# A change to a kernel

A Trainium2 kernel in Tile for eight cores. Each change is traced through the code before it is run; then its result is given, and at the end why.

## The inputs

From the reference program:

~~~python
kernel_name = 'mk_seq_postln_d2_jaxref_r8_e1020f'
~~~

The reference program's inputs, by name, type and shape, before any split over the cores:

~~~text
L0_attn_x: bfloat16 [16, 512, 128]
L0_attn_k1: bfloat16 [16, 128]
L0_attn_k2: bfloat16 [16, 128]
L0_attn_k3: bfloat16 [16, 128]
L0_attn_a1: bfloat16 [16, 64, 1]
L0_attn_a2: bfloat16 [16, 64, 1]
L0_attn_b1: bfloat16 [16, 64, 1]
L0_attn_b2: bfloat16 [16, 64, 1]
L0_attn_c: bfloat16 [16, 64, 1]
L0_attn_value_weight: bfloat16 [16, 128, 64]
L0_attn_output_weight: bfloat16 [16, 128, 64]
L0_ffn_Wr: bfloat16 [128, 8]
L0_ffn_br: bfloat16 [8]
L0_ffn_W1: bfloat16 [8, 128, 256]
L0_ffn_b1: bfloat16 [8, 256]
L0_ffn_W2: bfloat16 [8, 256, 128]
L0_ffn_b2: bfloat16 [8, 128]
L1_attn_Wqkv: bfloat16 [384, 128]
L1_attn_Wout: bfloat16 [128, 128]
L1_attn_Wpos: bfloat16 [16, 4]
L1_attn_coeffs: bfloat16 [4, 101]
L1_ffn_gate_w: bfloat16 [8, 128]
L1_ffn_shared_gate: bfloat16 [256, 128]
L1_ffn_shared_up: bfloat16 [256, 128]
L1_ffn_shared_down: bfloat16 [128, 256]
L1_ffn_r_gate: bfloat16 [8, 256, 128]
L1_ffn_r_up: bfloat16 [8, 256, 128]
L1_ffn_r_down: bfloat16 [8, 128, 256]
~~~

## The kernel

This version passes the check below.

~~~python
import numpy as np
import concourse.bass as bass
from concourse import mybir
BF = mybir.dt.bfloat16
FH = mybir.dt.float16
F32 = mybir.dt.float32
ACT = mybir.ActivationFunctionType
OP = mybir.AluOpType
AX = mybir.AxisListType
def input_shard_spec():
    c8 = ("core_a", "core_b", "hbm")
    return {
        "L0_attn_x": (c8, None, None),
        "L0_attn_a1": (c8, None, None),
        "L0_attn_a2": (c8, None, None),
        "L0_attn_b1": (c8, None, None),
        "L0_attn_b2": (c8, None, None),
        "L0_attn_c": (c8, None, None),
    }
def _pos_matrix():
    proto = np.linspace(0.0, 1.0, 64).astype(np.float32)
    d = np.abs(np.arange(-511, 513))
    d[-1] = 511
    rel = d.astype(np.float32) / np.float32(511)
    idx = np.clip(np.round(rel * np.float32(63)).astype(np.int64), 0, 63)
    m = np.zeros((64, 1024), np.float32)
    for t in range(64):
        k = idx - t
        m[t] = np.where(k >= 0, proto[np.maximum(k, 0)], 0.0)
    return m.astype(np.float16)
def kernel(tc, ins, outs):
    nc = tc.nc
    out = outs[0]
    V, S, G, T, Q = nc.vector, nc.scalar, nc.gpsimd, nc.tensor, nc.sync
    with (
        tc.manual_schedule(engines={mybir.EngineType.SP}),
        tc.sbuf_pool(name="cst", bufs=1) as cst,
        tc.sbuf_pool(name="wrk", bufs=2) as wrk,
        tc.psum_pool(name="ps", bufs=2) as ps,
        tc.tile_pool(name="dr", bufs=1, space=bass.MemoryType.DRAM) as drp,
    ):
        def const(shape, dt, name):
            return cst.tile(shape, dt, name=name, tag=name)
        def work(shape, dt, name, bufs=2):
            return wrk.tile(shape, dt, name=name, tag=name, bufs=bufs)
        def pw(shape, dt, name):
            return ps.tile(shape, dt, name=name, tag="w", bufs=2)
        def pq(shape, dt, name):
            return ps.tile(shape, dt, name=name, tag="qk", bufs=2)
        def py(shape, dt, name):
            return ps.tile(shape, dt, name=name, tag="y", bufs=1)
        def pv(shape, dt, name):
            return ps.tile(shape, dt, name=name, tag="pv", bufs=1)
        class Stream:
            def __init__(self, name, big, y):
                self.n, self.big, self.y = name, big, y
                self.p = pq if big else pw
            def w(self, shape, dt, name, bufs=1):
                return wrk.tile(shape, dt, name=name, tag=name + self.n, bufs=bufs)
        ident = const([128, 128], BF, "ident")
        G.memset(ident[:], 1.0)
        G.affine_select(out=ident[:], in_=ident[:], pattern=[[-1, 128]], compare_op=OP.is_equal, fill=0.0, base=0, channel_multiplier=1)
        iotf = wrk.tile([128, 512], F32, name="iotf", tag="th", bufs=2)
        G.iota(iotf[:], [[1, 512]], base=0, channel_multiplier=0, allow_small_or_imprecise_dtypes=True)
        tri = const([128, 512], BF, "tri")
        G.memset(tri[:], 1.0)
        G.affine_select(out=tri[:], in_=tri[:], pattern=[[1, 512]], compare_op=OP.is_ge, fill=0.0, base=0, channel_multiplier=-1)
        identh = const([128, 128], FH, "identh")
        V.tensor_copy(identh[:], ident[:])
        identf = const([128, 128], F32, "identf")
        V.tensor_copy(identf[:], ident[:])
        ones1 = const([128, 128], BF, "ones1")
        V.memset(ones1[:], 1.0)
        iw = const([128, 4, 8], F32, "iw")
        G.iota(iw[:], [[0, 4], [-1, 8]], base=8, channel_multiplier=0, allow_small_or_imprecise_dtypes=True)
        pcol = const([128, 1], F32, "pcol")
        G.iota(pcol[:], [[0, 1]], base=8, channel_multiplier=-1, allow_small_or_imprecise_dtypes=True)
        mhalf = const([128, 4], F32, "mhalf")
        V.memset(mhalf[:], -0.5)
        rm = const([128, 16], F32, "rm")
        V.tensor_reduce(rm[:], ident[:].rearrange("p (h d) -> p h d", h=16), AX.X, OP.add)
        xin = ins["L0_attn_x"]
        xb = [const([128, 4, 128], BF, f"x{b}") for b in range(2)]
        sraw = const([5, 128], BF, "sraw")
        for i, n in enumerate(("a1", "b1", "a2", "b2", "c")):
            Q.dma_start(out=sraw[i : i + 1, :], in_=ins["L0_attn_" + n].rearrange("h p o -> o (h p)"))
        Q.dma_start(out=xb[0][:], in_=xin[0].rearrange("(t p) w -> p t w", p=128))
        kraw = const([48, 128], BF, "kraw")
        for i in range(3):
            S.dma_start(out=kraw[16 * i : 16 * i + 16, :], in_=ins[f"L0_attn_k{i + 1}"][:, :])
        warm = const([128, 1], F32, "warm")
        V.memset(warm[:], 0.0)
        S.activation(warm[:], warm[:], ACT.Sin)
        vw = const([128, 16, 64], BF, "vw")
        Q.dma_start(out=vw[:], in_=ins["L0_attn_value_weight"].rearrange("h w a -> w h a"))
        Q.dma_start(out=xb[1][:], in_=xin[1].rearrange("(t p) w -> p t w", p=128))
        owr = wrk.tile([128, 16, 64], BF, name="owr", tag="sl", bufs=2)
        Q.dma_start(out=owr[:], in_=ins["L0_attn_output_weight"].rearrange("h w a -> w h a"))
        cf = const([4, 64], BF, "cf")
        G.dma_start(out=cf[:], in_=ins["L1_attn_coeffs"][:, 0:64])
        wpT = const([4, 16], BF, "wpT")
        G.dma_start(out=wpT[:], in_=ins["L1_attn_Wpos"].rearrange("h f -> f h"), allow_slow_non_contiguous=True)
        posm = nc.inline_tensor(_pos_matrix())
        pm = wrk.tile([64, 1024], FH, name="pm", tag="th", bufs=2)
        G.dma_start(out=pm[:], in_=posm[:, :])
        wr = const([128, 8], BF, "wr")
        G.dma_start(out=wr[:], in_=ins["L0_ffn_Wr"][:, :])
        br = const([1, 8], BF, "br")
        G.dma_start(out=br[:], in_=ins["L0_ffn_br"][None, :])
        b1p = const([128, 256], BF, "b1p")
        V.memset(b1p[:], 0.0)
        b1r = b1p[0:8]
        G.dma_start(out=b1r, in_=ins["L0_ffn_b1"][:, :])
        b2 = const([128, 128], BF, "b2")
        V.memset(b2[:], 0.0)
        G.dma_start(out=b2[0:8, :], in_=ins["L0_ffn_b2"][:, :])
        w1 = const([128, 8, 128, 2], BF, "w1")
        w2 = const([128, 8, 2, 128], BF, "w2")
        wqr = const([128, 3, 128], BF, "wqr")
        wor = const([128, 128], BF, "wor")
        gwr = const([8, 128], BF, "gwr")
        graw = const([128, 9, 2, 128], BF, "graw")
        uraw = const([128, 9, 2, 128], BF, "uraw")
        draw = const([128, 9, 128, 2], BF, "draw")
        def load_w():
            Q.dma_start(out=w1[:], in_=ins["L0_ffn_W1"].rearrange("e d (p c) -> d e p c", c=2))
            Q.dma_start(out=w2[:], in_=ins["L0_ffn_W2"].rearrange("e (p c) d -> p e c d", c=2))
            Q.dma_start(out=wqr[:], in_=ins["L1_attn_Wqkv"].rearrange("(k p) d -> p k d", p=128))
            Q.dma_start(out=wor[:], in_=ins["L1_attn_Wout"][:, :])
            Q.dma_start(out=gwr[:], in_=ins["L1_ffn_gate_w"][:, :])
        def load_ffn1():
            Q.dma_start(out=graw[:, 0:8], in_=ins["L1_ffn_r_gate"].rearrange("e (p c) h -> p e c h", c=2))
            Q.dma_start(out=graw[:, 8], in_=ins["L1_ffn_shared_gate"].rearrange("(p c) h -> p c h", c=2))
            Q.dma_start(out=uraw[:, 0:8], in_=ins["L1_ffn_r_up"].rearrange("e (p c) h -> p e c h", c=2))
            Q.dma_start(out=uraw[:, 8], in_=ins["L1_ffn_shared_up"].rearrange("(p c) h -> p c h", c=2))
            Q.dma_start(out=draw[:, 0:8], in_=ins["L1_ffn_r_down"].rearrange("e h (p c) -> h e p c", c=2))
            Q.dma_start(out=draw[:, 8], in_=ins["L1_ffn_shared_down"].rearrange("h (p c) -> h p c", c=2))
        def evac(dst, src, eng):
            if eng is S:
                S.copy(dst, src)
            else:
                eng.tensor_copy(dst, src)
        def transposes(dst, srcs, ncol, eng=V, scale=None):
            n = len(srcs)
            for i in range(0, n, 4):
                m = min(4, n - i)
                p = pw([128, 4, ncol], BF, "tps")
                for j in range(m):
                    T.transpose(p[:, j, :], srcs[i + j], ident[0:ncol, 0:ncol])
                if scale is not None:
                    S.activation(dst[:, i : i + m, :], p[:, 0:m, :], ACT.Copy, scale=scale)
                else:
                    evac(dst[:, i : i + m, :], p[:, 0:m, :], eng)
                yield
        kT = const([128, 48], BF, "kT")
        for _ in transposes(kT[:].rearrange("p (o k) -> p o k", o=1), [kraw[:]], 48):
            pass
        owT = const([128, 8, 128], BF, "owT")
        def prep_ow():
            v = wrk.tile([128, 64, 16], BF, name="owp", tag="sl", bufs=2)
            G.tensor_copy(v[:], owr[:].rearrange("w h a -> w a h"))
            yield from transposes(owT, [v[:, 8 * k : 8 * k + 8, :].rearrange("p a h -> p (a h)") for k in range(8)], 128, S)
        eb = const([128, 16, 896], BF, "eb")
        fdr = drp.tile([16, 1024], BF, name="fdr")
        def prep_pos():
            wps = pw([64, 16], F32, "wps")
            T.matmul(wps[:], lhsT=cf[:], rhs=wpT[:], start=True, stop=True)
            wc = const([64, 16], FH, "wc")
            V.tensor_copy(wc[:], wps[:])
            fsb = wrk.tile([16, 1024], BF, name="fsb", tag="hr", bufs=1)
            for i in range(2):
                fps = pw([16, 512], F32, "fps")
                T.matmul(fps[:], lhsT=wc[:], rhs=pm[:, 512 * i : 512 * i + 512], start=True, stop=True)
                S.activation(fsb[:, 512 * i : 512 * i + 512], fps[:], ACT.Exp)
            Q.dma_start(out=fdr[:], in_=fsb[:])
        def load_eb():
            for h in range(16):
                a = fdr[h, 0:1023]
                src = bass.AP(a.tensor, a.offset, [[1, 128], [1, 896]])
                Q.dma_start(out=eb[:, h, :], in_=src)
        wT = const([128, 4, 128], BF, "wT")
        gwT = const([128, 8], BF, "gwT")
        def prep_attn1():
            p = pw([128, 4, 128], BF, "tps")
            for j in range(3):
                T.transpose(p[:, j, :], wqr[:, j, :], ident[:])
            T.transpose(p[:, 3, :], wor[:], ident[:])
            S.copy(wT[:], p[:])
            p2 = pw([128, 8], BF, "gwp")
            T.transpose(p2[:], gwr[:], ident[0:8, 0:8])
            S.copy(gwT[:], p2[:])
            yield
        gT = const([128, 18, 128], BF, "gT")
        uT = const([128, 18, 128], BF, "uT")
        dT = const([128, 18, 128], BF, "dT")
        def prep_ffn1():
            yield from transposes(gT, [graw[:, i // 2, i % 2, :] for i in range(18)], 128, S)
            yield from transposes(uT, [uraw[:, i // 2, i % 2, :] for i in range(18)], 128, S)
            yield from transposes(dT, [draw[:, i // 2, :, i % 2] for i in range(18)], 128, scale=0.5)
        def layernorm(c, s, o, nt, eng):
            st = c.w([128, 4, 6], F32, "st")
            mv = c.w([128, 4, 2], F32, "mv")
            rs = c.w([128, 4], F32, "rs")
            nm = c.w([128, 4], F32, "nm")
            for t in range(nt):
                V.bn_stats(st[:, t, :], s[:, t, :])
            for t in range(nt):
                V.bn_aggr(mv[:, t, :], st[:, t, :])
            ve = c.w([128, 4], F32, "ve")
            V.tensor_scalar(ve[:, 0:nt], mv[:, 0:nt, 1], 1e-5, None, OP.add)
            G.tensor_tensor(rs[:, 0:nt], ve[:, 0:nt], mhalf[:, 0:nt], OP.pow)
            if S in eng:
                V.scalar_tensor_tensor(nm[:, 0:nt], mv[:, 0:nt, 0], -1.0, rs[:, 0:nt], OP.mult, OP.mult)
            for t in range(nt):
                e = eng[t % len(eng)]
                if e is S:
                    S.activation(o[:, t, :], s[:, t, :], ACT.Identity, scale=rs[:, t : t + 1], bias=nm[:, t : t + 1])
                else:
                    e.tensor_scalar(o[:, t, :], s[:, t, :], mv[:, t, 0:1], rs[:, t : t + 1], OP.subtract, OP.mult)
        def transpose_x(c, dst, src, idn, dt, nt=4, eng=V):
            p = c.p([128, 4, 128], dt, "xtp")
            for t in range(nt):
                T.transpose(p[:, t, :], src[:, t, :], idn[:])
            evac(dst[:, 0 : 128 * nt].rearrange("p (t n) -> p t n", t=nt), p[:, 0:nt, :], eng)
        def xt_tile(c, name, dt):
            return wrk.tile([128, 512], dt, name=name, tag="xT" + c.n, bufs=2)
        vst = [wrk.tile([128, 4, 64, 16], BF, name=f"vs{b}", tag=("xm", "msk")[b], bufs=1) for b in range(2)]
        vs = [[vst[b][:, t] for t in range(4)] for b in range(2)]
        x0T = [const([128, 512], BF, f"x0T{b}") for b in range(2)]
        x2T = [const([128, 512], FH, f"x2T{b}") for b in range(2)]
        zs = [const([128, 4, 48], F32, f"zs{b}") for b in range(2)]
        def l0x(c, b):
            xT = x0T[b]
            transpose_x(c, xT, xb[b], ident, BF, eng=V if b == 0 else S)
            yield
            z = c.p([128, 4, 48], F32, "z")
            for t in range(4):
                T.matmul(z[:, t, :], lhsT=xT[:, 128 * t : 128 * t + 128], rhs=kT[:], start=True, stop=True)
            V.tensor_copy(zs[b][:, :, 0:16], z[:, :, 0:16])
            V.tensor_scalar(zs[b][:, :, 16:48], z[:, :, 16:48], 20.0, -20.0, OP.min, OP.max)
            yield
        def l0v(c, b):
            xT = x0T[b]
            nh = 16 if c.big else 8
            for t in range(4):
                for h0 in range(0, 16, nh):
                    p = c.p([128, nh, 64], F32, "vp")
                    for h in range(h0, h0 + nh, 8):
                        T.matmul(p[:, h - h0 : h - h0 + 8, :], lhsT=xT[:, 128 * t : 128 * t + 128], rhs=vw[:, h : h + 8, :], start=True, stop=True)
                    evac(vs[b][t][:, :, h0 : h0 + nh], p[:].rearrange("p h a -> p a h"), V if (t % 2 and b == 0) else S)
                    yield
        def l0b(c, b, x1):
            z = zs[b]
            if b == 0:
                V.tensor_copy(p1[:], gv[:, 0])
                V.tensor_scalar(p2c[:], gv[:, 1], 20.0, -20.0, OP.min, OP.max)
            zc = work([128, 2, 4, 16], F32, "zc")
            V.tensor_tensor(zc[:, 0], z[:, :, 0:16], p1[:].rearrange("p t r h -> p t (r h)"), OP.add)
            V.tensor_scalar(zc[:, 0], zc[:, 0], 20.0, -20.0, OP.min, OP.max)
            V.tensor_tensor(zc[:, 1], z[:, :, 16:32], z[:, :, 32:48], OP.subtract)
            V.tensor_tensor(zc[:, 1], zc[:, 1], p2c[:].rearrange("p t r h -> p t (r h)"), OP.subtract)
            cr = work([128, 2, 4, 16], BF, "cr")
            S.activation(cr[:], zc[:], ACT.Exp)
            yield
            den = c.p([128, 4, 16], F32, "den")
            for t in range(4):
                for u in range(t):
                    T.matmul(den[:, t, :], lhsT=ones1[:], rhs=cr[:, 0, u, :], start=(u == 0), stop=False)
                T.matmul(den[:, t, :], lhsT=tri[:, 0:128], rhs=cr[:, 0, t, :], start=(t == 0), stop=False)
                T.matmul(den[:, t, :], lhsT=ident[:], rhs=cr[:, 1, t, :], start=False, stop=True)
            cva = wrk.tile([128, 4, 64, 16], BF, name="cv", tag="every", bufs=1)
            cv, rv = [], []
            for t in range(4):
                c1 = cva[:, t]
                r1 = wrk.tile([128, 64, 16], BF, name=f"rv{t}", tag=("th", "sl")[t % 2], bufs=2)
                V.tensor_tensor(c1, vs[b][t], cr[:, 0, t : t + 1, :].to_broadcast([128, 64, 16]), OP.mult)
                re = G if (b == 1 and t % 2 == 1) else V
                re.tensor_tensor(r1[:], vs[b][t], cr[:, 1, t : t + 1, :].to_broadcast([128, 64, 16]), OP.mult)
                cv.append(c1)
                rv.append(r1)
                if t == 0:
                    rd = work([128, 4, 16], F32, "rd")
                    V.reciprocal(rd[:], den[:])
                    rdr = work([128, 4, 8, 16], F32, "rdr", bufs=1)
                    V.tensor_copy(rdr[:], rd[:].unsqueeze(2).to_broadcast([128, 4, 8, 16]))
                    rdp = c.p([128, 512], F32, "rdp")
                    for u in range(4):
                        T.matmul(rdp[:, 128 * u : 128 * u + 128], lhsT=rdr[:, u].rearrange("p a h -> p (a h)"), rhs=identf[:], start=True, stop=True)
                    rden = work([128, 512], F32, "rden", bufs=1)
                    S.copy(rden[:], rdp[:])
                yield
            y = c.y([128, 4, 128], F32, "y0")
            for t in range(4):
                T.matmul(y[:, t, :], lhsT=x0T[b][:, 128 * t : 128 * t + 128], rhs=ident[:], start=(t == 0), stop=False, skip_group_check=True)
            nk = 2 if c.big else 1
            for k in range(0, 8, nk):
                p = c.p([128, nk, 512], F32, "cum")
                for j in range(nk):
                    for t in range(4):
                        T.matmul(p[:, j, 128 * t : 512], lhsT=cv[t][:, 8 * (k + j) : 8 * (k + j) + 8, :], rhs=tri[:, 0 : 512 - 128 * t],
                                 start=(t == 0), stop=False, skip_group_check=True)
                    for t in range(4):
                        T.matmul(p[:, j, 128 * t : 128 * t + 128], lhsT=rv[t][:, 8 * (k + j) : 8 * (k + j) + 8, :], rhs=ident[:],
                                 start=False, stop=(t == 3), skip_group_check=True)
                o = work([128, 2, 512], BF, "o0", bufs=3)
                V.tensor_tensor(o[:, 0:nk], p[:, 0:nk], rden[:].unsqueeze(1).to_broadcast([128, nk, 512]), OP.mult)
                for j in range(nk):
                    for t in range(4):
                        T.matmul(y[:, t, :], lhsT=o[:, j, 128 * t : 128 * t + 128], rhs=owT[:, k + j, :],
                                 start=False, stop=(k + j == 7), skip_group_check=True)
                yield
            layernorm(c, y, x1, 4, [V] if b == 0 else [S])
            yield
        def argmax8(c, l, nt):
            mx = c.w([128, 4], F32, "mx")
            V.tensor_reduce(mx[:, 0:nt], l[:, 0:nt, :], AX.X, OP.max)
            eq = c.w([128, 4, 8], F32, "eq")
            V.tensor_tensor(eq[:, 0:nt], l[:, 0:nt], mx[:, 0:nt].unsqueeze(2).to_broadcast([128, nt, 8]), OP.is_equal)
            V.tensor_tensor(eq[:, 0:nt], eq[:, 0:nt], iw[:, 0:nt], OP.mult)
            m2 = c.w([128, 4], FH, "m2")
            V.tensor_reduce(m2[:, 0:nt], eq[:, 0:nt], AX.X, OP.max)
            return mx, m2
        def bcast_T(c, col, nt, name):
            p = c.p([128, 512], F32, name)
            for t in range(nt):
                T.matmul(p[:, 128 * t : 128 * t + 128], lhsT=col[:, t : t + 1].to_broadcast([128, 128]), rhs=identh[:], start=True, stop=True)
            return p
        def ffn0(c, b, x1, x2, ln):
            xT = xt_tile(c, "x1T", FH)
            transpose_x(c, xT, x1, identh, FH)
            l = c.p([128, 4, 8], F32, "l0")
            for t in range(4):
                T.matmul(l[:, t, :], lhsT=xT[:, 128 * t : 128 * t + 128], rhs=wr[:], start=True, stop=False)
                T.matmul(l[:, t, :], lhsT=ones1[0:1, :], rhs=br[:], start=False, stop=True)
            mx, m2 = argmax8(c, l, 4)
            d = c.w([128, 4, 8], F32, "ld")
            V.tensor_tensor(d[:], l[:], mx[:].unsqueeze(2).to_broadcast([128, 4, 8]), OP.subtract)
            S.activation(d[:], d[:], ACT.Exp)
            yield
            ip = bcast_T(c, m2, 4, "idp")
            idx = work([128, 512], FH, "idx")
            V.tensor_copy(idx[:], ip[:])
            yield
            m = wrk.tile([128, 8, 512], FH, name="msk", tag="msk", bufs=1)
            xm = wrk.tile([128, 8, 512], FH, name="xm", tag="xm", bufs=1)
            for e in (6, 7, 0, 1, 2, 3, 4, 5):
                V.tensor_scalar(m[:, e, :], idx[:], float(8 - e), None, OP.is_equal)
                (G if e > 5 else V).tensor_tensor(xm[:, e, :], xT[:], m[:, e, :], OP.mult)
                if e % 4 == 1:
                    yield
            ohT = work([128, 512], BF, "ohT", bufs=1)
            V.tensor_scalar(ohT[:], idx[:], pcol[:], None, OP.is_equal)
            mp = c.w([128, 4], F32, "mp")
            V.tensor_reduce(mp[:], d[:], AX.X, OP.add)
            V.reciprocal(mp[:], mp[:])
            yield
            h = work([128, 2, 512], BF, "h0", bufs=1)
            pc = [c.p([128, 512], F32, "hp") for _ in range(2)]
            for e in (0, 1, 2, 3, 4, 5, 6, 7):
                for i in range(2):
                    T.matmul(pc[i][:], lhsT=w1[:, e, :, i], rhs=xm[:, e, :], start=(e == 0), stop=False)
                if e % 2:
                    yield
            for i in range(2):
                T.matmul(pc[i][:], lhsT=b1p[:].rearrange("k (p c) -> k p c", c=2)[:, :, i], rhs=ohT[:], start=False, stop=True)
                if i == 0 and c.big:
                    S.activation(h[:, i, :], pc[i][:], ACT.Relu)
                else:
                    V.tensor_scalar(h[:, i, :], pc[i][:], 0.0, None, OP.max)
            yield
            y = c.y([128, 4, 128], F32, "y1")
            for t in range(4):
                T.matmul(y[:, t, :], lhsT=ohT[:, 128 * t : 128 * t + 128], rhs=b2[:], start=(t == 0), stop=False, skip_group_check=True)
            for e in (0, 1, 2, 6, 3, 4, 5, 7):
                hm = work([128, 2, 512], BF, "hmg" if e > 5 else "hm", bufs=2)
                (G if e > 5 else V).tensor_tensor(hm[:], h[:], m[:, e : e + 1, :].to_broadcast([128, 2, 512]), OP.mult)
                for i in range(2):
                    for t in range(4):
                        T.matmul(y[:, t, :], lhsT=hm[:, i, 128 * t : 128 * t + 128], rhs=w2[:, e, i, :],
                                 start=False, stop=(e == 7 and i == 1), skip_group_check=True)
                yield
            s = work([128, 4, 128], F32, "s", bufs=1)
            for t in range(4):
                V.scalar_tensor_tensor(s[:, t, :], y[:, t, :], mp[:, t : t + 1], x1[:, t, :], OP.mult, OP.add)
            layernorm(c, s, x2, 4, ln)
            yield
        def qkv(c, b, x2, res, e1):
            xT = x2T[b]
            transpose_x(c, xT, x2, identh, FH, eng=e1)
            xR = xt_tile(c, "x2R", FH)
            V.tensor_copy(xR[:].rearrange("p (t n) -> p t n", t=4), xT[:].rearrange("p (t n) -> p t n", t=4)[:, :, ::-1])
            qT = work([128, 512], BF, "qT")
            kT_ = work([128, 512], BF, "kT_")
            qz = [work([128, 16, 256], BF, "qz", bufs=3) for _ in range(2)]
            va = work([128, 4, 16, 9], BF, "va")
            G.memset(va[:, :, :, 8:9], 1.0)
            yield
            p = c.p([128, 512], F32, "qp")
            T.matmul(p[:], lhsT=wT[:, 0, :], rhs=xT[:], start=True, stop=True)
            evac(qT[:], p[:], V)
            p = c.p([128, 512], F32, "qp")
            T.matmul(p[:], lhsT=wT[:, 1, :], rhs=xR[:], start=True, stop=True)
            evac(kT_[:], p[:], e1)
            yield
            for h in range(16):
                for qh in range(2):
                    (G if h % 4 == 3 else V).tensor_scalar(qz[qh][:, h, :], qT[:, 256 * qh : 256 * qh + 256], rm[:, h : h + 1], None, OP.mult)
                if h % 8 == 7:
                    yield
            p = c.p([128, 4, 128], F32, "vp1")
            for t in range(4):
                T.matmul(p[:, t, :], lhsT=xR[:, 128 * t : 128 * t + 128], rhs=wT[:, 2, :], start=True, stop=True)
            evac(va[:, :, :, 0:8], p[:].rearrange("p t (h d) -> p t h d", h=16), e1)
            res.extend((qz, kT_, va))
            yield
        SC = float(8.0 ** -0.5)
        cnt = [0]
        def attn(b, r, o1):
            qz, kT_, va = r
            for qh in range(2):
                acc = pv([128, 2, 16, 9], F32, "acc")
                first = True
                for gp in range(2):
                    for k in range(2):
                        h0 = 8 * gp + 4 * k
                        for jt in range(4):
                            s = pq([128, 4, 256], F32, "sc")
                            for i in (0, 2):
                                T.matmul(s[:, i : i + 2, :], lhsT=kT_[:, 128 * jt : 128 * jt + 128],
                                         rhs=qz[qh][:, h0 + i : h0 + i + 2, :], start=True, stop=True)
                            pr = work([128, 4, 256], BF, "pr", bufs=6)
                            S.activation(pr[:], s[:], ACT.Exp, scale=SC)
                            off = 384 - 128 * jt + 256 * qh
                            ebv = eb[:, h0 : h0 + 4, off : off + 256]
                            eng = G if cnt[0] % 4 == 3 else V
                            cnt[0] += 1
                            prv = pr[:]
                            eng.tensor_tensor(prv, prv, ebv, OP.mult)
                            for i in range(4):
                                for it in range(2):
                                    T.matmul(acc[:, it, h0 + i, :], lhsT=pr[:, i, 128 * it : 128 * it + 128], rhs=va[:, jt, h0 + i, :],
                                             start=first, stop=(jt == 3), skip_group_check=True)
                                    first = False
                            yield
                rc = work([128, 2, 16], F32, "rc")
                V.reciprocal(rc[:], acc[:, :, :, 8])
                V.tensor_tensor(o1[:, 2 * qh : 2 * qh + 2, :].rearrange("p t (h d) -> p t h d", h=16), acc[:, :, :, 0:8],
                                rc[:].unsqueeze(3).to_broadcast([128, 2, 16, 8]), OP.mult)
        def proj(c, b, o1, x3, t0, nt, eng):
            oT = xt_tile(c, "oT", BF)
            transpose_x(c, oT, o1[:, t0 : t0 + nt], ident, BF, nt)
            p = c.y([128, 4, 128], F32, "yp")
            for t in range(nt):
                T.matmul(p[:, t, :], lhsT=oT[:, 128 * t : 128 * t + 128], rhs=wT[:, 3, :], start=True, stop=False)
                T.matmul(p[:, t, :], lhsT=x2T[b][:, 128 * (t0 + t) : 128 * (t0 + t) + 128], rhs=identh[:], start=False, stop=True)
            layernorm(c, p, x3[:, t0 : t0 + nt], nt, eng)
            yield
        def ffn1(c, x3, fin, t0, nt, eng):
            n = 128 * nt
            x3v = x3[:, t0 : t0 + nt]
            xT = xt_tile(c, "x3T", FH)
            transpose_x(c, xT, x3v, identh, FH, nt)
            l = c.p([128, 4, 8], F32, "l1")
            for t in range(nt):
                T.matmul(l[:, t, :], lhsT=xT[:, 128 * t : 128 * t + 128], rhs=gwT[:], start=True, stop=True)
            mx, m2 = argmax8(c, l, nt)
            sg = c.w([128, 4], F32, "sg")
            S.activation(sg[:, 0:nt], mx[:, 0:nt], ACT.Tanh, scale=0.5)
            sgh = c.w([128, 4], FH, "sgh")
            V.tensor_scalar(sgh[:, 0:nt], sg[:, 0:nt], 0.5, 0.5, OP.mult, OP.add)
            yield
            ip = bcast_T(c, m2, nt, "idp")
            idx = work([128, 512], FH, "idx")
            V.tensor_copy(idx[:, 0:n], ip[:, 0:n])
            sp = bcast_T(c, sgh, nt, "scp")
            xsT = xt_tile(c, "xsT", FH)
            V.tensor_tensor(xsT[:, 0:n], xT[:, 0:n], sp[:, 0:n], OP.mult)
            m = wrk.tile([128, 8, 512], FH, name="msk", tag="msk", bufs=1)
            xm = wrk.tile([128, 8, 512], FH, name="xm", tag="xm", bufs=1)
            yield
            y = c.y([128, 4, 128], F32, "y2")
            for t in range(nt):
                T.matmul(y[:, t, :], lhsT=xT[:, 128 * t : 128 * t + 128], rhs=identh[:], start=(t == 0), stop=False, skip_group_check=True)
            def swiglu(ci, pairs, h):
                gp = c.p([128, 512], F32, "gp")
                up = c.p([128, 512], F32, "up")
                for i, (e, xx) in enumerate(pairs):
                    st, sp_ = i == 0, i == len(pairs) - 1
                    T.matmul(gp[:, 0:n], lhsT=gT[:, 2 * e + ci, :], rhs=xx, start=st, stop=sp_)
                    T.matmul(up[:, 0:n], lhsT=uT[:, 2 * e + ci, :], rhs=xx, start=st, stop=sp_)
                th = work([128, 512], F32, "th")
                S.activation(th[:, 0:n], gp[:, 0:n], ACT.Tanh, scale=0.5)
                sl = work([128, 512], F32, "sl")
                V.scalar_tensor_tensor(sl[:, 0:n], th[:, 0:n], 1.0, gp[:, 0:n], OP.add, OP.mult)
                V.tensor_tensor(h[:, ci, 0:n], sl[:, 0:n], up[:, 0:n], OP.mult)
            hs = work([128, 2, 512], BF, "h0", bufs=1)
            for ci in range(2):
                swiglu(ci, [(8, xT[:, 0:n])], hs)
                for e in range(4 * ci, 4 * ci + 4):
                    V.tensor_scalar(m[:, e, 0:n], idx[:, 0:n], float(8 - e), None, OP.is_equal)
                    (G if e % 4 == 3 else V).tensor_tensor(xm[:, e, 0:n], xsT[:, 0:n], m[:, e, 0:n], OP.mult)
                yield
            for ci in range(2):
                for t in range(nt):
                    T.matmul(y[:, t, :], lhsT=hs[:, ci, 128 * t : 128 * t + 128], rhs=dT[:, 16 + ci, :],
                             start=False, stop=False, skip_group_check=True)
            hr = work([128, 2, 512], BF, "hr", bufs=1)
            for ci in range(2):
                swiglu(ci, [(e, xm[:, e, 0:n]) for e in range(8)], hr)
                yield
            for e in (0, 1, 2, 6, 3, 4, 5, 7):
                hm = work([128, 2, 512], BF, "hmg" if e > 5 else "hm", bufs=2)
                (G if e > 5 and nt == 4 else V).tensor_tensor(hm[:, :, 0:n], hr[:, :, 0:n], m[:, e : e + 1, 0:n].to_broadcast([128, 2, n]), OP.mult)
                for ci in range(2):
                    for t in range(nt):
                        T.matmul(y[:, t, :], lhsT=hm[:, ci, 128 * t : 128 * t + 128], rhs=dT[:, 2 * e + ci, :],
                                 start=False, stop=(e == 7 and ci == 1), skip_group_check=True)
                yield
            layernorm(c, y, fin, nt, eng)
            yield
        def send(b, fin, t0, nt):
            ev_ = wrk.tile([128, 8, 512], BF, name="every", tag="every", bufs=1)[:, :, 0 : 128 * nt]
            with tc.collective(replica_groups=[list(range(8))], shared_outs=[ev_[:]], sems=1) as cc:
                (recv,) = cc.sems
                cc.remote_dma_broadcast_einops(ev_[:], fin[:, 0:nt].rearrange("p t w -> p (t w)"), remote_sem=recv, repeat="R p f -> S p R f")
                cc.wait_inc(recv, 16, acquire=[ev_[:]])
            o = out.rearrange("(r b) (t p) w -> b t p r w", b=2, p=128)[b]
            e = ev_[:].rearrange("p r (t w) -> t p r w", t=nt)
            for t in range(nt):
                (Q if t % 2 == 0 else S).dma_start(out=o[t0 + t], in_=e[t])
        def drive(main, side, k, drain=True):
            for _ in main:
                for _ in range(k):
                    next(side, None)
            if drain:
                for _ in side:
                    pass
        def run(g):
            for _ in g:
                pass
        def chain(*gs):
            for g in gs:
                yield from g
        x1 = [const([128, 4, 128], FH, f"x1_{b}") for b in range(2)]
        x2 = [const([128, 4, 128], FH, f"x2_{b}") for b in range(2)]
        x3 = [const([128, 4, 128], FH, f"x3_{b}") for b in range(2)]
        o1 = [const([128, 4, 128], BF, f"o1_{b}") for b in range(2)]
        fin = [const([128, 4, 128], BF, f"fin{i}") for i in range(3)]
        A = Stream("a", True, py)
        B = Stream("b", False, pv)
        C = Stream("b", False, py)
        LOW = -4000
        def low(g):
            while True:
                with tc.high_priority(offset=LOW):
                    try:
                        next(g)
                    except StopIteration:
                        return
                yield
        def tail(c, b, f, t0, nt, e1, e2):
            yield from proj(c, b, o1[b], x3[b], t0, nt, e1)
            yield from ffn1(c, x3[b], fin[f], t0, nt, e2)
            send(b, fin[f], t0, nt)
        run(l0x(A, 0))
        MAGIC = 12582912.0
        TWOPI = 2 * np.pi
        abp = pq([128, 5], BF, "abp")
        T.transpose(abp[:], sraw[:], ident[0:5, 0:5])
        abf = const([128, 5], F32, "abf")
        V.tensor_scalar(abf[:, 0:4:2], abp[:, 0:4:2], float(1.0 / (511.0 * TWOPI)), None, OP.mult)
        V.tensor_scalar(abf[:, 1:4:2], abp[:, 1:4:2], float(1.0 / TWOPI), None, OP.mult)
        cblk = const([128, 2], FH, "cblk")
        V.memset(cblk[:], 0.0)
        sinv = []
        for f in range(2):
            sarg = wrk.tile([128, 512], F32, name="sarg", tag="pr", bufs=6)
            skk = wrk.tile([128, 512], F32, name="skk", tag="pr", bufs=6)
            sv = wrk.tile([128, 512], FH, name="sinv", tag="o0", bufs=3)
            V.tensor_scalar(sarg[:], iotf[:], abf[:, 2 * f : 2 * f + 1], abf[:, 2 * f + 1 : 2 * f + 2], OP.mult, OP.add)
            V.tensor_scalar(skk[:], sarg[:], MAGIC, None, OP.add)
            V.scalar_tensor_tensor(skk[:], skk[:], MAGIC, sarg[:], OP.subtract, OP.subtract)
            S.activation(sv[:], skk[:], ACT.Sin, scale=float(-TWOPI))
            sinv.append(sv)
        V.tensor_copy(cblk[0:64, 0:1], abp[0:64, 4:5])
        V.tensor_copy(cblk[64:128, 1:2], abp[64:128, 4:5])
        pps = pq([128, 4, 2, 2], F32, "pps")
        for f in range(2):
            for t in range(4):
                T.matmul(pps[:, t, f, :], lhsT=sinv[f][:, t * 128 : t * 128 + 128], rhs=cblk[:], start=True, stop=True)
        mine = const([128, 16], F32, "mine")
        V.tensor_copy(mine[:], pps[:].rearrange("p t f h -> p (t f h)"))
        gat = const([128, 8, 16], F32, "gat")
        with tc.collective(replica_groups=[list(range(8))], shared_outs=[gat[:]], sems=1) as cc:
            (recv,) = cc.sems
            cc.remote_dma_broadcast_einops(gat[:], mine[:], remote_sem=recv, repeat="R p f -> S p R f")
            cc.wait_inc(recv, 16, acquire=[gat[:]])
        gv = gat[:].rearrange("p r (t f h) -> p f t r h", t=4, f=2)
        p1 = const([128, 4, 8, 2], F32, "p1")
        p2c = const([128, 4, 8, 2], F32, "p2c")
        prep_pos()
        r0, r1 = [], []
        run(l0v(A, 0))
        load_w()
        load_ffn1()
        load_eb()
        run(prep_ow())
        side = low(chain(l0x(B, 1), l0v(B, 1), prep_attn1(), prep_ffn1(), l0b(B, 1, x1[1])))
        for _ in range(6):
            next(side)
        drive(l0b(A, 0, x1[0]), side, 2, False)
        drive(ffn0(A, 0, x1[0], x2[0], [V]), side, 1, False)
        drive(qkv(A, 0, x2[0], r0, S), side, 2, True)
        drive(attn(0, r0, o1[0]), low(chain(ffn0(C, 1, x1[1], x2[1], [G]), qkv(C, 1, x2[1], r1, V))), 1)
        side = low(tail(C, 0, 0, 0, 4, [V], [V]))
        side2 = low(tail(C, 1, 1, 0, 2, [V], [V]))
        for n, _ in enumerate(attn(1, r1, o1[1])):
            if n < 16:
                next(side, None)
            elif n == 16:
                run(side)
            else:
                next(side2, None)
        run(side2)
        run(tail(A, 1, 2, 2, 2, [V], [V]))
~~~

## The check

Each version is built for the chip and then run in the instruction-level simulator with its race detector on. The run must end, and the outputs must be finite and agree with the reference within bounds. A version can fail by a data race, a semaphore race, a deadlock, NaN or inf, wrong values, a read of memory that it has not written, or a refusal by the build. The simulator fills memory that was never written with NaN and refuses most reads of bytes that still belong to an earlier tile. Tile gives a tile its slot at its first write; tiles of one tag take their slots in the order in which the code first writes them, while other ready work may be reordered; a deadlock over slots is found when the kernel is built. The race detector takes semaphore waits and drains, with what follows from them, as order. Queue order serves between TensorE's matmuls and transposes, except in the row-tile case below; on another engine it does not order a compute instruction's write after an earlier compute instruction's read, whatever the distance. It also counts as data races, when nothing orders them, two engines on one PSUM bank and 32-partition quadrant, reads included; two matmuls from different row tiles of one tiling mode into one bank and quadrant; and two Pool instructions in which different Q7 cores both read or both write the same 16 partitions, the cores being counted from each operand's start partition. A wait on an engine's compute instruction covers its earlier compute instructions. Most reads of SBUF or PSUM bytes last written under another tensor's name are refused, padding included.

## Change 1, to the kernel above

~~~diff
--- before.py
+++ after.py
@@ -67,8 +67,6 @@
         G.affine_select(out=tri[:], in_=tri[:], pattern=[[1, 512]], compare_op=OP.is_ge, fill=0.0, base=0, channel_multiplier=-1)
         identh = const([128, 128], FH, "identh")
         V.tensor_copy(identh[:], ident[:])
-        identf = const([128, 128], F32, "identf")
-        V.tensor_copy(identf[:], ident[:])
         ones1 = const([128, 128], BF, "ones1")
         V.memset(ones1[:], 1.0)
         iw = const([128, 4, 8], F32, "iw")
@@ -167,11 +165,13 @@
             T.matmul(wps[:], lhsT=cf[:], rhs=wpT[:], start=True, stop=True)
             wc = const([64, 16], FH, "wc")
             V.tensor_copy(wc[:], wps[:])
+            zb = const([16, 1], F32, "zb")
+            V.tensor_scalar(zb[:], sinv[1][0:16, 0:1], 0.0, None, OP.mult)
             fsb = wrk.tile([16, 1024], BF, name="fsb", tag="hr", bufs=1)
             for i in range(2):
                 fps = pw([16, 512], F32, "fps")
                 T.matmul(fps[:], lhsT=wc[:], rhs=pm[:, 512 * i : 512 * i + 512], start=True, stop=True)
-                S.activation(fsb[:, 512 * i : 512 * i + 512], fps[:], ACT.Exp)
+                S.activation(fsb[:, 512 * i : 512 * i + 512], fps[:], ACT.Exp, bias=zb[:])
             Q.dma_start(out=fdr[:], in_=fsb[:])
         def load_eb():
             for h in range(16):
@@ -224,7 +224,7 @@
             evac(dst[:, 0 : 128 * nt].rearrange("p (t n) -> p t n", t=nt), p[:, 0:nt, :], eng)
         def xt_tile(c, name, dt):
             return wrk.tile([128, 512], dt, name=name, tag="xT" + c.n, bufs=2)
-        vst = [wrk.tile([128, 4, 64, 16], BF, name=f"vs{b}", tag=("xm", "msk")[b], bufs=1) for b in range(2)]
+        vst = [wrk.tile([128, 4, 64, 16], BF, name=f"vs{b}", tag=("xm", "qz")[b], bufs=(1, 3)[b]) for b in range(2)]
         vs = [[vst[b][:, t] for t in range(4)] for b in range(2)]
         x0T = [const([128, 512], BF, f"x0T{b}") for b in range(2)]
         x2T = [const([128, 512], FH, f"x2T{b}") for b in range(2)]
@@ -268,10 +268,10 @@
                     T.matmul(den[:, t, :], lhsT=ones1[:], rhs=cr[:, 0, u, :], start=(u == 0), stop=False)
                 T.matmul(den[:, t, :], lhsT=tri[:, 0:128], rhs=cr[:, 0, t, :], start=(t == 0), stop=False)
                 T.matmul(den[:, t, :], lhsT=ident[:], rhs=cr[:, 1, t, :], start=False, stop=True)
-            cva = wrk.tile([128, 4, 64, 16], BF, name="cv", tag="every", bufs=1)
+            cva = wrk.tile([128, 4, 64, 16], BF, name="cv", tag="every", bufs=1) if b == 0 else None
             cv, rv = [], []
             for t in range(4):
-                c1 = cva[:, t]
+                c1 = cva[:, t] if b == 0 else wrk.tile([128, 64, 16], BF, name=f"cv{t}", tag="pr", bufs=6)[:]
                 r1 = wrk.tile([128, 64, 16], BF, name=f"rv{t}", tag=("th", "sl")[t % 2], bufs=2)
                 V.tensor_tensor(c1, vs[b][t], cr[:, 0, t : t + 1, :].to_broadcast([128, 64, 16]), OP.mult)
                 re = G if (b == 1 and t % 2 == 1) else V
@@ -281,11 +281,15 @@
                 if t == 0:
                     rd = work([128, 4, 16], F32, "rd")
                     V.reciprocal(rd[:], den[:])
-                    rdr = work([128, 4, 8, 16], F32, "rdr", bufs=1)
-                    V.tensor_copy(rdr[:], rd[:].unsqueeze(2).to_broadcast([128, 4, 8, 16]))
+                    rh = work([128, 4, 16], BF, "rh")
+                    V.tensor_copy(rh[:], rd[:])
+                    rdr = work([128, 2, 4, 8, 16], BF, "rdr", bufs=1)
+                    V.tensor_copy(rdr[:, 0], rh[:].unsqueeze(2).to_broadcast([128, 4, 8, 16]))
+                    V.tensor_tensor(rdr[:, 1], rd[:].unsqueeze(2).to_broadcast([128, 4, 8, 16]), rh[:].unsqueeze(2).to_broadcast([128, 4, 8, 16]), OP.subtract)
                     rdp = c.p([128, 512], F32, "rdp")
                     for u in range(4):
-                        T.matmul(rdp[:, 128 * u : 128 * u + 128], lhsT=rdr[:, u].rearrange("p a h -> p (a h)"), rhs=identf[:], start=True, stop=True)
+                        for j in range(2):
+                            T.matmul(rdp[:, 128 * u : 128 * u + 128], lhsT=rdr[:, j, u].rearrange("p a h -> p (a h)"), rhs=ident[:], start=(j == 0), stop=(j == 1))
                     rden = work([128, 512], F32, "rden", bufs=1)
                     S.copy(rden[:], rdp[:])
                 yield
@@ -549,15 +553,6 @@
         A = Stream("a", True, py)
         B = Stream("b", False, pv)
         C = Stream("b", False, py)
-        LOW = -4000
-        def low(g):
-            while True:
-                with tc.high_priority(offset=LOW):
-                    try:
-                        next(g)
-                    except StopIteration:
-                        return
-                yield
         def tail(c, b, f, t0, nt, e1, e2):
             yield from proj(c, b, o1[b], x3[b], t0, nt, e1)
             yield from ffn1(c, x3[b], fin[f], t0, nt, e2)
@@ -598,22 +593,23 @@
         gv = gat[:].rearrange("p r (t f h) -> p f t r h", t=4, f=2)
         p1 = const([128, 4, 8, 2], F32, "p1")
         p2c = const([128, 4, 8, 2], F32, "p2c")
+        r0, r1 = [], []
+        run(l0x(B, 1))
+        run(l0v(A, 0))
         prep_pos()
-        r0, r1 = [], []
-        run(l0v(A, 0))
         load_w()
         load_ffn1()
         load_eb()
         run(prep_ow())
-        side = low(chain(l0x(B, 1), l0v(B, 1), prep_attn1(), prep_ffn1(), l0b(B, 1, x1[1])))
-        for _ in range(6):
-            next(side)
-        drive(l0b(A, 0, x1[0]), side, 2, False)
+        run(l0v(B, 1))
+        run(prep_attn1())
+        side = chain(l0b(B, 1, x1[1]), prep_ffn1())
+        drive(l0b(A, 0, x1[0]), side, 1, False)
         drive(ffn0(A, 0, x1[0], x2[0], [V]), side, 1, False)
-        drive(qkv(A, 0, x2[0], r0, S), side, 2, True)
-        drive(attn(0, r0, o1[0]), low(chain(ffn0(C, 1, x1[1], x2[1], [G]), qkv(C, 1, x2[1], r1, V))), 1)
-        side = low(tail(C, 0, 0, 0, 4, [V], [V]))
-        side2 = low(tail(C, 1, 1, 0, 2, [V], [V]))
+        drive(qkv(A, 0, x2[0], r0, S), side, 1, False)
+        drive(attn(0, r0, o1[0]), chain(side, ffn0(C, 1, x1[1], x2[1], [V]), qkv(C, 1, x2[1], r1, V)), 1)
+        side = tail(C, 0, 0, 0, 4, [V], [V])
+        side2 = tail(C, 1, 1, 0, 2, [V], [V])
         for n, _ in enumerate(attn(1, r1, o1[1])):
             if n < 16:
                 next(side, None)
~~~

### Trace

1. Hunks in order.
 - The const `identf` (128x128 fp32, 512 B per partition) goes.
 - `prep_pos` gains `zb` [16,1], made from `sinv[1]`, and passes it as the bias of two Exp activations.
 - `vst[1]` moves from tag `msk` to tag `qz` (bufs 3).
 - In `l0b`, `cva` on tag `every` stays only for b == 0. For b == 1 four `cv{t}` tiles go on tag `pr` (bufs 6).
 - `rdr` becomes bf16 [128,2,4,8,16] with a new `rh`, and the `rdp` matmuls double to two per 128 columns.
 - `low` and `LOW` go.
 - The driver is reordered: `l0x(B,1)`, `l0v(B,1)` and `prep_attn1` run whole, `side = chain(l0b(B, 1, x1[1]), prep_ffn1())`, `l0b(A)` is driven with k=1, `ffn0(C,...)` takes `[V]`, and the streams lose their lowered priority.

2. `identf`: its only reader was the `rdp` matmul, which now has `rhs=ident[:]`. `ident` is bf16 and so is `rdr`. No other line names `identf`, so the removal closes.

3. `zb`: are the bytes of `sinv[1]` written first, under that name? `sinv.append(sv)` comes after `S.activation(sv[:], ...)`, and `prep_pos()` is called later in the code. Tag `o0` has 3 slots, two of them taken by the `sinv` tiles, and the first `o0` work tile is written in `l0b`. The sine is finite, so times 0.0 it gives zero. The bias is a [16,1] fp32 operand on partitions 0 to 15, as is the output. Closed.

4. `rdr` split: `rh = bf16(rd)`, and `rdr[:,1]` holds `rd - rh` in bf16. Each 128-column slice of `rdp` gets j=0 with start and j=1 with stop, one group after another, none open together. The sum is `rd` to about 16 bits. Bytes: 2*4*8*16*2 = 2048, equal to the former 4*8*16*4 = 2048. The V subtraction takes two SBUF inputs, both from partition 0. Closed.

5. `vst[1]` on `qz`: 4*64*16*2 = 8192 B, and the `qz` tile is 16*256*2 = 8192 B. First writes in code order: vs1, the two of `qkv(A)`, the two of `qkv(C)`. The fourth needs vs1 released, which the readers in `l0b(B)` do; they stand before `qkv(C)` in the chain. The fifth needs `qz[0]` of stream A, released when qh=0 of `attn(0)` ends, which does not depend on C. This tag does not block by itself.

6. `cv{t}` on `pr`: 2048 B each, six slots, earlier holders `sarg`/`skk` (four tiles) read long before. The four B tiles fit, and `pr` work tiles come in `attn(0)`. No cycle within this tag.

7. The driver order of `l0b(A)` and `l0b(B)`. In `drive`, each step of main is followed by k=1 steps of side. Side now starts with `l0b(B)`, whose first yield follows `cr`, so the two generators run in lockstep. `p1` and `p2c` are written by A's first step, ahead of B's first read. Good so far.
 In the code before the change, 6 steps in advance plus 2 per step over A's 1+4+4+1 = 10 steps gave 26 side steps. `l0x` (2), `l0v` (8), `prep_attn1` (1) and `prep_ffn1` (3 times 5 = 15) make 26, so `l0b(B)` began only after the whole of `l0b(A)`. That separation is gone.

8. Which slots do both generators share? `r1 = wrk.tile(... tag=("th", "sl")[t % 2], bufs=2)`. Per stream, t=0 and t=2 use `th`, t=1 and t=3 use `sl`. Code order now:
 - main step 2: A rv0 on `th`, slot one.
 - side step 2: B rv0 on `th`, slot two.
 - main step 3: A rv1 on `sl`, slot one.
 - side step 3: B rv1 on `sl`, slot two.
 - main step 4: A rv2 on `th`, the third live tile of a two-slot tag.
 Earlier holders `iotf` and `pm` (`th`), and `owr` and `owp` (`sl`), have finished reads that do not wait on these tiles, so they free their slots; they add none.

9. Can A rv2 get a slot? It needs A rv0 or B rv0 released, which happens after the last reader. The readers of A rv0 are the matmuls `lhsT=rv[t][:, 8 * (k + j) : ...]` for every k up to 6 with j=1. The last of those writes the fourth `cum` tile; tag `qk` has two slots, so it needs the earlier `cum` tiles evacuated by `V.tensor_tensor(o[:, 0:nk], p[:, 0:nk], ...)`. That evacuation reads `p` after all the t matmuls, t=2 with A rv2 included. So A rv0 is released only after A rv2 has been written.

10. Could B rv0 go first? Its last reader is in B's cum loop, eight tiles on `pw` with two slots, and each evacuation needs B rv2. B rv2 is on `th` and its first write stands in the code after that of A rv2, so it is served later, and it finds no slot either. Could A rv2 be placed before B rv0? Tiles of one tag are first written in code order, and B rv0 stands before A rv2. The removed priorities change nothing here. The cycle is closed: A rv2 waits for a slot, the slot holders wait for rv2 tiles.

11. `sl` has the same shape: A rv1, B rv1, then A rv3 and B rv3. It is a second cycle, independent of the first.

12. Remaining places, briefly. In PSUM, A uses `qk` and `y`, B uses `w` and `pv`, so y tiles of the two streams do not collide, and B's `den`, `rdp` and `cum` rotate through `w`. `prep_ffn1` now trails, yet its end stands before `ffn1` reads `gT`. SBUF space changes by a few hundred bytes downward. No operand is illegal by the printed lines.

13. Forecast: the two-slot tags `th` and `sl` are asked to hold four mutually dependent `rv` tiles each, since `l0b(A)` and `l0b(B)` now interleave. This holds on every schedule and is met when the kernel is built, ahead of any value or race. A deadlock over slots is expected.

Verdict before the run: it deadlocks (chance of passing: 3 in 100).

### Result

The version deadlocked.

~~~text
concourse.bass_interp.DeadlockException: Deadlock detected!
Tile every_2307 (needed by I-2308, InstRemoteDMABroadcastHostgenTriggerAnt from kernel.py::527) is waiting for a slot of tag 'every' (without tag= or offset=, a tile's tag is its name) of pool 'wrk' (bufs=1); all of that tag's slots are held by cv_407.
Tile cum_581 (needed by I-582, InstMatmult from kernel.py::304) is waiting for a slot of tag 'qk' of pool 'ps' (bufs=2); all of that tag's slots are held by cum_492, cum_539.
Tile cum_566 (needed by I-567, InstMatmult from kernel.py::304) is waiting for a slot of tag 'w' of pool 'ps' (bufs=2); all of that tag's slots are held by cum_524, rdp_455.
Tile rden_464 (needed by I-465, InstTensorCopy from kernel.py::294) is waiting for a slot of tag 'rden' (without tag= or offset=, a tile's tag is its name) of pool 'wrk' (bufs=1); all of that tag's slots are held by rden_427.
Tile rv2_473 (needed by I-475, InstTensorTensor from kernel.py::278) is waiting for a slot of tag 'th' of pool 'wrk' (bufs=2); all of that tag's slots are held by rv0_408, rv0_445.
Tile rv3_480 (needed by I-482, InstTensorTensor from kernel.py::278) is waiting for a slot of tag 'sl' of pool 'wrk' (bufs=2); all of that tag's slots are held by rv1_466, rv1_470.
If the tiles on a line above must be live at the same time, raise bufs= for their tag or give some of them another tag.
Core 0, ins I-479, InstTensorTensor from kernel.py::278 deadlocked waiting for instruction I-475, InstTensorTensor from kernel.py::278 to start in instruction I-479
Core 0, ins I-486, InstTensorTensor from kernel.py::278 deadlocked waiting for instruction I-482, InstTensorTensor from kernel.py::278 to start in instruction I-486
Core 0, ins I-499, InstMatmult from kernel.py::307 deadlocked waiting for instruction I-475, InstTensorTensor from kernel.py::278 to complete in instruction I-499
[cut]
~~~

## Trying a fix

Steps 8 to 11 found it: rv2_473 and rv3_480 are stream A's, behind rv0_408/rv0_445 and rv1_466/rv1_470. Left out there: B's rden_464 waits for A's rden_427, read by A's later evacuations, whose `o0` tiles come behind B's. Both need separate slots.

~~~diff
--- before.py
+++ after.py
@@ -270,11 +270,12 @@
                 T.matmul(den[:, t, :], lhsT=ident[:], rhs=cr[:, 1, t, :], start=False, stop=True)
             cva = wrk.tile([128, 4, 64, 16], BF, name="cv", tag="every", bufs=1) if b == 0 else None
+            rva = wrk.tile([128, 4, 64, 16], BF, name="rv", tag="qz", bufs=3) if b == 1 else None
             cv, rv = [], []
             for t in range(4):
                 c1 = cva[:, t] if b == 0 else wrk.tile([128, 64, 16], BF, name=f"cv{t}", tag="pr", bufs=6)[:]
-                r1 = wrk.tile([128, 64, 16], BF, name=f"rv{t}", tag=("th", "sl")[t % 2], bufs=2)
+                r1 = rva[:, t] if b == 1 else wrk.tile([128, 64, 16], BF, name=f"rv{t}", tag=("th", "sl")[t % 2], bufs=2)[:]
                 V.tensor_tensor(c1, vs[b][t], cr[:, 0, t : t + 1, :].to_broadcast([128, 64, 16]), OP.mult)
                 re = G if (b == 1 and t % 2 == 1) else V
-                re.tensor_tensor(r1[:], vs[b][t], cr[:, 1, t : t + 1, :].to_broadcast([128, 64, 16]), OP.mult)
+                re.tensor_tensor(r1, vs[b][t], cr[:, 1, t : t + 1, :].to_broadcast([128, 64, 16]), OP.mult)
                 cv.append(c1)
                 rv.append(r1)
@@ -291,5 +292,5 @@
                         for j in range(2):
                             T.matmul(rdp[:, 128 * u : 128 * u + 128], lhsT=rdr[:, j, u].rearrange("p a h -> p (a h)"), rhs=ident[:], start=(j == 0), stop=(j == 1))
-                    rden = work([128, 512], F32, "rden", bufs=1)
+                    rden = wrk.tile([128, 512], F32, name="rden", tag=("rden", "pr")[b], bufs=(1, 6)[b])
                     S.copy(rden[:], rdp[:])
                 yield
~~~

A keeps two slots each of `th` and `sl`; B's four rv slices fill one 8192-byte `qz` slot beside vs1, before `qkv(A)` asks for it. B's four cv tiles and its 2048-byte rden take five of six `pr` slots. No space is added. Remaining tags are served in code order: B's 14 steps end within `ffn0(A)`, before `attn(0)` uses `pr` or `pv`. The remaining risk is a race or value fault that the deadlock hid. Chance of passing: 86 in 100.

The patched version passed the check.

The run confirms that the patch as a whole ends the deadlock; the patched version was not run on a chip. The patch cures the fault and keeps the interleaving. No run tested the `rden` hunk alone, so its need rests on the code. B's rv tile takes the second `qz` slot and the first `qz` tile of `qkv(A)` the third, so the second `qz` tile of `qkv(A)` now waits for vs1. `bufs=2` on `rden` is another place, for 2048 more bytes.

## Why change 1 failed

The deciding rule is that tiles of one tag are first written in code order, as the check states, and that a slot returns only after its last reader. Two generators in lockstep then need slots for everything both hold until their accumulation groups close, wherever those groups cannot close without the tile that waits for such a slot. Before the change the same `r1` line was safe because all 26 side steps went on earlier yields, so `l0b(B)` began after `l0b(A)`.

On a chip. The build stops while the instructions are being ordered, so no program exists and nothing reaches a chip.

The trace in hindsight. The forecast was right. Steps 8 to 11 decided it, and they hold, as does the recount in step 7. The trace does not mention `rden` with `bufs=1`, shared by both streams; by the code order on `o0` it closes a further cycle, which no run tested alone. The patched version keeps the interleaving, the `qz` and `pr` moves and the `zb` bias, so its pass bears out step 3 and both moves in the simulator. The slot counts of steps 5 and 6 are those of the version before the patch, without B's rv tile on `qz` and B's `rden` on `pr`.

To carry over. When a change makes two generators run in lockstep, list, for each tag they share, the first writes in code order, and check whether a tile that has to wait is needed before the tiles that hold its slots can be released, through an accumulation group or through the order on another shared tag.
